# A change to a kernel

A Trainium2 kernel in raw Bass for eight cores. Each change is traced through the code before it is run; then its result is given, and at the end why.

## The inputs

From the reference program:

~~~python
kernel_name = 'mk_decoder_preln_d2_seqx_r2_6e9c13'
~~~

The reference program's inputs, by name, type and shape, before any split over the cores:

~~~text
x: float32 [8, 100, 512]
ctx_768: float32 [8, 722, 384]
L0_attn_time_decay: float32 [512]
L0_attn_time_first: float32 [512]
L0_attn_w_tk: float32 [512, 512]
L0_attn_w_tv: float32 [512, 512]
L0_attn_w_tr: float32 [512, 512]
L0_attn_w_ck: float32 [512, 2048]
L0_attn_w_cv: float32 [2048, 512]
L0_attn_w_cr: float32 [512, 512]
L0_attn_ln1_g: float32 [512]
L0_attn_ln1_b: float32 [512]
L0_attn_ln2_g: float32 [512]
L0_attn_ln2_b: float32 [512]
L0_attn_mix_k: float32 [1, 1, 512]
L0_attn_mix_v: float32 [1, 1, 512]
L0_attn_mix_r: float32 [1, 1, 512]
L0_attn_cmix_k: float32 [1, 1, 512]
L0_attn_cmix_r: float32 [1, 1, 512]
L0_xattn_Wq: float32 [512, 512]
L0_xattn_bq: float32 [512]
L0_xattn_Wk: float32 [384, 512]
L0_xattn_bk: float32 [512]
L0_xattn_Wv: float32 [384, 512]
L0_xattn_bv: float32 [512]
L0_xattn_Wo: float32 [512, 512]
L0_xattn_bo: float32 [512]
L0_ffn_centroids: float32 [8, 512]
L0_ffn_W1: float32 [8, 512, 2048]
L0_ffn_b1: float32 [8, 2048]
L0_ffn_W2: float32 [8, 2048, 512]
L0_ffn_b2: float32 [8, 512]
L1_attn_weight_q: float32 [512, 512]
L1_attn_weight_k: float32 [512, 512]
L1_attn_weight_v: float32 [512, 512]
L1_attn_theta: float32 [512]
L1_xattn_Wq: float32 [512, 1024]
L1_xattn_Wk: float32 [384, 1024]
L1_xattn_Wv: float32 [384, 1024]
L1_xattn_Wo: float32 [1024, 512]
L1_xattn_bo: float32 [512]
L1_ffn_qweights: int32 [6, 512, 512]
L1_ffn_scales: float32 [6, 512, 32]
L1_ffn_biases: float32 [6, 512]
L1_ffn_lora_a: float32 [6, 32, 512]
L1_ffn_lora_b: float32 [6, 512, 32]
L1_ffn_ln_gamma: float32 [3, 512]
L1_ffn_ln_beta: float32 [3, 512]
~~~

## The kernel

This version passes the check below. Parts that the changes do not touch are left out, as marked.

~~~python
from contextlib import ExitStack
import concourse.bass as bass
from concourse import mybir
from concourse.alu_op_type import AluOpType as ALU
F32, F32R, I32 = mybir.dt.float32, mybir.dt.float32r, mybir.dt.int32
ACT = mybir.ActivationFunctionType
AX = mybir.AxisListType
CORES = 8
P = 128
B, S, C = 8, 100, 512
KC = C // P
NKV, CKV = 722, 384
KX = CKV // P
KH = NKV // 2
KPARTS = (slice(0, KH + KH % 2), slice(KH + KH % 2, NKV))
# ... lines 16 to 19 left out
E = 8
NJ = FF // C
LAYERS = 6
GROUP, RANK = 16, 32
EPS, NEG_INF, CLAMP = 1e-5, -1e38, 1e4
# ... lines 25 to 57 left out
def places():
    at = [b % RING for b in range(len(STREAM))]
    after = [b - RING for b in range(len(STREAM))]
    last = {("scale", 1): ("w", "xWq0"), ("q", 2): ("w", "xWq1"), ("scale", 2): ("scale", 0), ("q", 3): ("scale", 1),
# ... lines 62 to 69 left out
class Steps:
    def __init__(self, eng, sem):
        self.eng, self.sem, self.n = eng, sem, 0
# ... lines 73 to 75 left out
    def settle(self):
        self.eng.wait_ge(self.sem, self.n)
class Core:
    def __init__(self, nc, ctx, d):
        self.nc, self.d, self.ctx = nc, d, ctx
        self.sems = {}
        self.ps = ctx.enter_context(nc.psum_tensor("ps", [P, 8, 512], F32))
        sb = lambda n, shape, dt=F32: ctx.enter_context(nc.sbuf_tensor(n, shape, dt))
        self.sb = sb
        self.x = sb("x", [S, C])
        self.u = sb("u", [S, C])
        self.xn = sb("xn", [S, C])
        self.stat = sb("stat", [S, 6])
        self.mv = sb("mv", [S, 2])
        self.rstd = sb("rstd", [S, 1])
        self.power = sb("power", [S, 1])
        self.par = sb("par", [P, N_PARAMS])
        self.ident = sb("ident", [P, P])
        (self.ctx_t,), (self.ctx_low,) = self.shared([("ctx_t", [P, KX, NKV], F32)], [("ctx_low", [P, KX, NKV], F32R)])
        self.xt = sb("xt", [P, KC, S])
        self.xp = sb("xp", [P, 2, KC, S], F32R)
        self.nmax = sb("nmax", [S, PROBS, 1])
        self.bound = sb("bound", [S, PROBS, 1])
        self.low_clamp = sb("low_clamp", [S, 1])
        self.own_rows = sb("own_rows", [P, 2])
        self.rec = sb("rec", [S, H])
        self.rec_t = sb("rec_t", [H, S])
        self.bo_row = sb("bo_row", [S, C])
        (self.ring,), (self.ring_low,) = self.shared([("ring", [P, RING, KC, C], F32)], [("ring_low", [P, RING, KC, C], F32R)])
        self.load = [self.sem(f"block_load{i}") for i in range(RING)]
        self.loads = []
        seen = [0] * RING
        for b, (kind, _) in enumerate(STREAM):
            seen[PLACE[b]] += 16 * (KC if kind == "scale" else 1)
            self.loads.append(seen[PLACE[b]])
        self.norms = 0
        self.free = {}
    def shared(self, *all_wanted):
        sets = []
        for wanted in all_wanted:
            with ExitStack() as st:
                sets.append([st.enter_context(self.nc.sbuf_tensor(n, shape, dt)) for n, shape, dt in wanted])
        size = max(sum(-(-4 * np_prod(s[1:]) // 64) * 64 for _, s, _ in wanted) for wanted in all_wanted)
        self.sb(all_wanted[0][0][0] + "_space", [P, size // 4])
        return sets
    def sem(self, name):
        if name not in self.sems:
            self.sems[name] = self.ctx.enter_context(self.nc.semaphore(name))
        return self.sems[name]
    def col(self, name, i=0, n=1):
        return self.par[:, COL[name] + i:COL[name] + i + n]
    def slot(self, b):
        return self.ring[:, PLACE[b]]
    def wait_block(self, eng, b):
        eng.wait_ge(self.load[PLACE[b]], self.loads[b])
    def load_block(self, sp, b):
# ... lines 132 to 134 left out
        sem, d = self.load[PLACE[b]], self.d
        if kind == "w":
            sp.dma_start(self.slot(b), d["w"][d["w_at"][what]].rearrange("p (k n) -> p k n", n=C)).then_inc(sem, 16)
        elif kind == "kv":
            sp.dma_start(self.slot(b)[:, 0:KX], d["kv"][d["kv_at"][what]].rearrange("p (k n) -> p k n", n=C)).then_inc(sem, 16)
        elif kind == "q":
            sp.dma_start(self.slot(b).bitcast(I32), d["qw"][what].rearrange("p (k n) -> p k n", n=C)).then_inc(sem, 16)
        else:
            n = P // GROUP
            for k in range(KC):
                part = d["scales"][what, n * k:n * k + n, :].unsqueeze(1).to_broadcast([n, GROUP, C])
                sp.dma_start(self.slot(b)[:, k], part).then_inc(sem, 16)
def spread(cols, n=S):
    return cols.unsqueeze(2).to_broadcast([cols.shape[0], cols.shape[1], n])
def norm(m, dve, own, src, dst, eps=EPS):
    m.norms += 1
    own(dve.bn_stats(m.stat[:, :], src))
    own.settle()
    own(dve.bn_aggr(m.mv[:, :], m.stat[:, :]))
    own.settle()
    dve.tensor_scalar(m.mv[:, 1:2], m.mv[:, 1:2], eps, None, ALU.add).then_inc(m.sem("norm_var"), 1)
    dve.wait_ge(m.sem("norm_rstd"), m.norms)
    return dve.tensor_scalar(dst, src, m.mv[:, 0:1], m.rstd[:, 0:1], ALU.subtract, ALU.mult)
# ... lines 158 to 163 left out
def to_channels(m, pe, src, bank, chunks=KC):
    for k in range(chunks):
        last = pe.transpose(m.ps[:, bank, k * S:(k + 1) * S], src[:, k * P:(k + 1) * P], m.ident[0:S, 0:S])
    return last
def turned(m, bank, chunks=KC):
    return m.ps[:, bank, 0:chunks * S].rearrange("p (k s) -> p k s", s=S)
def linear_channels(m, pe, b, src, bank):
    m.wait_block(pe, b)
    for c in range(KC):
        for k in range(KC):
            last = pe.matmul(m.ps[:, bank, c * S:(c + 1) * S], m.slot(b)[:, k, c * P:(c + 1) * P], src[:, k, :],
                             start=k == 0, stop=k == KC - 1)
    return last
def linear_tokens(m, pe, b, src, bank, start=True, stop=True):
    m.wait_block(pe, b)
    for k in range(KC):
        last = pe.matmul(m.ps[0:S, bank, :], src[:, k, :], m.slot(b)[:, k, :], start=start and k == 0, stop=stop and k == KC - 1)
    return last
def mix_tokens(m, dve, own, h, step, wanted, done):
# ... lines 183 to 185 left out
    for to, mix in wanted:
        for k in range(KC):
            dve.scalar_tensor_tensor(to[:, k], step[:, k], m.col(mix, k), h[:, k, 0:S], ALU.mult, ALU.add).then_inc(m.sem(done), 1)
class TimeMix:
    def __init__(self, m, sb, mixes, state):
        self.m = m
        self.h = sb("tm_h", [P, KC, S + 1])
        self.a, self.b = mixes
        self.k, self.v, self.r, self.mx, self.qq, self.aa, self.t, self.f, self.top = state
        self.blocks = [AT["w", n] for n in ("w_tk", "w_tv", "w_tr")]
        for i, b in enumerate(self.blocks):
            m.free[b] = (m.sem("tm_mm"), i + 1)
    def tensor(self, pe, beside):
        m = self.m
        pe.wait_ge(m.sem("const_load"), 16)
        keep_warm(m, pe, 7, 8)
        pe.wait_ge(m.sem("tm_norm"), 1)
        to_channels(m, pe, m.xn, 3).then_inc(m.sem("tm_turn"), 1)
# ... lines 204 to 209 left out
    def tensor_back(self, pe):
        m = self.m
        pe.wait_ge(m.sem("tm_ry"), 1)
        for k in range(KC):
            last = pe.transpose(m.ps[0:S, 3, k * P:(k + 1) * P], self.a[:, 0, k, :], m.ident[:, :])
        last.then_inc(m.sem("tm_back"), 1)
    def scalar(self, act, beside):
# ... lines 217 to 221 left out
        act.activation(self.v[:, :, :], turned(m, 1), ACT.Copy).then_inc(m.sem("tm_v"), 1)
# ... lines 223 to 229 left out
        act.activation(self.r[:, :, :], turned(m, 2), ACT.Exp, scale=-1.0).then_inc(m.sem("tm_v"), 1)
# ... lines 231 to 234 left out
    def vector(self, dve, own):
# ... lines 236 to 243 left out
        norm(m, dve, own, m.u[:, :], m.xn[:, :]).then_inc(m.sem("tm_norm"), 1)
# ... lines 245 to 302 left out
        own(dve.tensor_tensor(f[:, 0], f[:, 0], f[:, 1], ALU.add))
        own.settle()
        dve.wait_ge(m.sem("tm_mm"), 3)
        dve.tensor_tensor(self.a[:, 0], f[:, 0], top[:, :, :], ALU.mult).then_inc(m.sem("tm_ry"), 1)
        dve.wait_ge(m.sem("tm_back"), 1)
        own(dve.tensor_tensor(m.u[:, :], m.ps[0:S, 3, :], m.u[:, :], ALU.add))
        own.settle()
class WideMLP:
    A_BANK, T_BANK, Y_BANK = 0, 2, 4
    def __init__(self, m, name, experts, pairs, bufs, relu, plain=None):
        self.m, self.name, self.experts, self.pairs, self.relu, self.plain = m, name, experts, pairs, relu, plain
        self.n = experts * NJ
        self.whole = 2 if relu else 0
        self.fast = list(range(self.n)) if relu else [0, self.n - 2, self.n - 1]
        self.lag = 2 if relu else 3
        self.order = mlp_order(experts)
        self.index = {o: i for i, o in enumerate(self.order)}
        self.raw = [AT["w", (name, second, s)] for second, s in self.order]
        self.hs, self.hb, self.hg, self.hp = bufs
        for i, b in enumerate(self.raw):
            m.free[b] = (self.sem("a_mm"), i + 1) if i < self.whole else self.split(i)
    def sem(self, n):
        return self.m.sem(f"{self.name}_{n}")
# ... lines 326 to 330 left out
    def pair(self, i):
# ... lines 332 to 335 left out
    def high(self, act, i, part=slice(0, KC)):
        m = self.m
        if part.start == 0:
# ... lines 339 to 341 left out
        ins = act.activation(self.pair(i)[:, 0, part], m.slot(self.raw[i])[:, part], ACT.Copy)
        if part.stop == KC:
            ins.then_inc(self.split(i, "high")[0], 1)
    def low(self, eng, i):
        m = self.m
        eng.wait_ge(*self.split(i, "high"))
        eng.tensor_tensor(self.pair(i)[:, 1], m.slot(self.raw[i]), self.pair(i)[:, 0].bitcast(F32),
                          ALU.subtract).then_inc(self.split(i)[0], 1)
    def product(self, pe, bank, src, i, start, stop):
        if i < self.whole:
            return linear_tokens(self.m, pe, self.raw[i], self.plain, bank, start, stop)
# ... lines 353 to 355 left out
        w = self.pair(i)
        for k in range(KC):
            for a, b in ((0, 0), (1, 0), (0, 1)):
                last = pe.matmul(self.m.ps[0:S, bank, :], src[:, a, k, :], w[:, b, k, :], start=start and k == 0 and a == b,
                                 stop=stop and k == KC - 1 and b == 1)
        return last
    def tensor(self, pe, beside):
        m, n = self.m, self.n
        for s in range(-2, n + self.lag - 2):
# ... lines 365 to 369 left out
            if 0 <= s + 1 < n:
# ... lines 371 to 374 left out
                to_channels(m, pe, self.hs[:, t % 2], self.T_BANK + t % 2).then_inc(self.sem("turn"), 1)
            beside(s)
            b = s - self.lag + 2
            if b >= 0:
# ... lines 379 to 382 left out
                self.product(pe, self.Y_BANK + e % 2, self.hp[:, b % 2], self.index[1, b], j == 0, j == NJ - 1
                             ).then_inc(self.sem("b_mm"), 1)
    def evac(self, act, t):
# ... lines 386 to 389 left out
        act.activation(self.hs[:, t % 2], m.ps[0:S, self.A_BANK + t % 2, :], ACT.Relu if self.relu else ACT.Copy
                       ).then_inc(self.sem("evac"), 1)
    def activate(self, act, t):
# ... lines 393 to 395 left out
        if self.relu:
            act.wait_ge(self.sem("turn"), t + 1)
            act.activation(self.hb[:, t % 2], turned(m, self.T_BANK + t % 2), ACT.Square).then_inc(self.sem("hb"), 1)
        else:
            act.wait_ge(self.sem("hb"), t + 1)
            act.activation(self.hg[:, t % 2], self.hb[:, t % 2], ACT.Gelu).then_inc(self.sem("hg"), 1)
        if t in self.fast:
            self.round(act, t)
    def round(self, act, t):
# ... lines 405 to 407 left out
        if t in self.fast:
            ins = act.activation(self.hp[:, t % 2, 0], self.hidden(t), ACT.Copy)
        else:
            ins = act.activation(self.hp[:, t % 2, 0], self.hb[:, t % 2], ACT.Gelu)
# ... lines 412 to 435 left out
    def vector(self, dve, finish, beside):
# ... lines 437 to 439 left out
        def bias(t):
# ... lines 441 to 443 left out
            dve.tensor_tensor(self.hb[:, t % 2], turned(m, self.T_BANK + t % 2), spread(m.col("b1", t * KC, KC)),
                              ALU.add).then_inc(self.sem("hb"), 1)
        for s in range(-1, n):
            t = s + 1
            if s == 0:
                bias(t)
# ... lines 450 to 452 left out
            if s != 0 and t < n:
                bias(t)
# ... lines 455 to 471 left out
def split_tokens_scalar(m, act, src, ready, name):
    act.wait_ge(*ready)
    act.activation(m.xp[:, 0], src, ACT.Copy).then_inc(m.sem(f"{name}_x_high"), 1)
# ... lines 475 to 507 left out
class ChannelMix:
    GATE_BANK = 5
    def __init__(self, m, sb, tm, mlp):
        self.m, self.mlp = m, mlp
        self.h, self.a, self.b = tm.h, tm.a, tm.b
        self.gate = m.o[:, 0:C]
        self.t = m.xn
        self.cr = AT["w", "w_cr"]
        m.free[self.cr] = (m.sem("cm_cr"), 1)
    def tensor(self, pe, ahead):
        m = self.m
        pe.wait_ge(m.sem("cm_norm"), 1)
        to_channels(m, pe, m.xn, 3).then_inc(m.sem("cm_turn"), 1)
# ... lines 521 to 528 left out
    def scalar(self, act, ahead):
# ... lines 530 to 532 left out
        def gate():
            act.wait_ge(m.sem("cm_cr"), 1)
            act.wait_ge(m.sem("L0_x_low"), 1)
            act.activation(self.gate, m.ps[0:S, self.GATE_BANK, :], ACT.Exp, scale=-1.0).then_inc(m.sem("cm_exp"), 1)
        self.mlp.scalar(act, gate)
    def vector(self, dve, own):
        m = self.m
        norm(m, dve, own, m.u[:, :], m.xn[:, :]).then_inc(m.sem("cm_norm"), 1)
        own(dve.tensor_tensor(m.x[:, :], m.x[:, :], m.u[:, :], ALU.add))
        dve.wait_ge(m.sem("cm_turn"), 1)
        for k in range(KC):
            own(dve.tensor_scalar(self.h[:, k, 1:], m.ps[:, 3, k * S:(k + 1) * S], m.col("ln2_g", k), m.col("ln2_b", k),
                                  ALU.mult, ALU.add))
# ... lines 546 to 548 left out
        def gate():
            dve.wait_ge(m.sem("cm_exp"), 1)
            own(dve.tensor_scalar(self.gate, self.gate, 1.0, None, ALU.add))
            own.settle()
            own(dve.reciprocal(self.gate, self.gate))
            own.settle()
        def finish(e):
            dve.wait_ge(m.sem("L0_b_mm"), NJ)
            own(dve.tensor_tensor(self.t[:, :], m.ps[0:S, WideMLP.Y_BANK, :], self.gate, ALU.mult))
            own.settle()
            own(dve.tensor_tensor(m.x[:, :], m.x[:, :], self.t[:, :], ALU.add))
            own.settle()
        self.mlp.vector(dve, finish, gate)
class KeysValues:
    def __init__(self, m, name, D, wk, wv, kt, vv, bias, banks, high=None):
        self.banks, self.highs = banks, high
        self.m, self.name, self.D, self.kt, self.vv, self.bias = m, name, D, kt, vv, bias
        self.w = wk + wv
        KG = 2 * KC
        self.groups = [("k", i, i, g) for i in range(len(wk)) for g in range(KG)]
        self.keys = len(self.groups)
        self.groups += [("v", i, len(wk) + i, r) for i in range(len(wv)) for r in range(KVC)]
        self.done = [max(g + 1 for g, group in enumerate(self.groups) if group[2] == b) for b in range(len(self.w))]
        for b, block in enumerate(self.w):
            m.free[block] = (m.sem(f"{name}_kv_mm"), self.done[b])
    def last_use(self, bank):
        return max([g + 1 for g in range(len(self.groups)) if self.banks[g % len(self.banks)] == bank], default=1)
    def rows(self, r):
        return P if r < KVC - 1 else KVR
    def high(self, act, b):
# ... lines 579 to 582 left out
        act.activation(self.highs[:, b % 2], m.slot(self.w[b])[:, 0:KX], ACT.Copy).then_inc(m.sem(f"{self.name}_w_high"), 1)
    def low(self, dve, b):
        m = self.m
        dve.wait_ge(m.sem(f"{self.name}_w_high"), b + 1)
        dve.tensor_tensor(m.ring_low[:, PLACE[self.w[b]], 0:KX], m.slot(self.w[b])[:, 0:KX], self.highs[:, b % 2].bitcast(F32),
                          ALU.subtract).then_inc(m.sem(f"{self.name}_w_low"), 1)
    def tensor(self, pe, lo, hi):
# ... lines 590 to 594 left out
        for g in range(lo, hi):
# ... lines 596 to 599 left out
            bank = self.banks[g % n]
# ... lines 601 to 604 left out
            else:
# ... lines 606 to 608 left out
                w, ctx = (m.slot(self.w[b]),), (m.ctx_t,)
                passes = ((0, 0),)
            for k in range(KX):
                for pw, pc in passes:
                    first, final = k == 0 and (pw, pc) == passes[0], k == KX - 1 and (pw, pc) == passes[-1]
                    if what == "k":
                        n, c = divmod(j, KC)
                        part = KPARTS[n]
                        last = pe.matmul(m.ps[:, bank, 0:part.stop - part.start], w[pw][:, k, c * P:(c + 1) * P], ctx[pc][:, k, part],
                                         start=first, stop=final)
                    else:
                        last = pe.matmul(m.ps[0:self.rows(j), bank, :], ctx[pc][:, k, j * P:j * P + self.rows(j)], w[pw][:, k, :],
                                         start=first, stop=final)
            last.then_inc(m.sem(f"{self.name}_kv_mm"), 1)
    def scalar(self, act, lo, hi):
        m = self.m
        for g in range(lo, hi):
            what, i, _, j = self.groups[g]
            act.wait_ge(m.sem(f"{self.name}_kv_mm"), g + 1)
            bank = self.banks[g % len(self.banks)]
            if what == "k":
                n, c = divmod(j, KC)
                part = KPARTS[n]
                to, of = self.kt[:, i * KC + c, part], m.ps[:, bank, 0:part.stop - part.start]
                if self.bias:
                    ins = act.activation(to, of, ACT.Identity, bias=m.col("bk", c))
                else:
                    ins = act.activation(to, of, ACT.Copy)
            else:
                if g == self.keys:
                    act.wait_ge(m.sem(f"{self.name}_pad"), 1)
                hs, n = C // self.D, self.rows(j)
                ins = act.activation(self.vv[0:n, j, i * hs:(i + 1) * hs, :],
                                     m.ps[0:n, bank, :].rearrange("p (h d) -> p h d", d=self.D), ACT.Copy)
# ... lines 643 to 645 left out
class Attention:
    S_BANK, T_BANK, O_BANK = 0, 4, 7
    N = H // 2
    TURNS = (slice(0, 5), slice(5, 10), slice(10, 2 * KVC))
    def __init__(self, m, name, D, kv, clip, pick, bufs):
        self.m, self.name, self.D, self.kv, self.clip, self.pick = m, name, D, kv, clip, pick
        self.pr, self.pt, self.ot, self.qh = bufs
        self.slots = self.pr.shape[1]
        self.width = KPARTS[0].stop if clip else KH
        self.parts = H * D // C
    def sem(self, n):
        return self.m.sem(f"{self.name}_{n}")
# ... lines 658 to 664 left out
    def slot(self, p, j):
        return (2 * p + j) % self.slots
    def probs(self, p, j):
        return self.pr[:, self.slot(p, j), 0:NKV]
    def nmax(self, p, j):
        return self.m.nmax[:, self.slot(p, j)]
# ... lines 671 to 679 left out
    def tensor(self, pe, fill):
        m, D = self.m, self.D
        pe.wait_ge(m.sem("probs_pad"), 1)
        def score(p):
# ... lines 684 to 687 left out
            for n, part in enumerate((slice(0, self.width), slice(self.width, NKV))):
                for j in range(2):
                    rows = slice(j * P // 2, (j + 1) * P // 2)
                    last = pe.matmul(self.scores(j)[:, n, 0:part.stop - part.start], self.qh[rows, p, :], self.kv.kt[rows, c, part],
                                     start=True, stop=True)
                    if n == 1:
                        last.then_inc(self.sem("s_mm"), 1)
        def turn(p):
            for b, part in enumerate(self.TURNS):
                if p >= 1:
                    pe.wait_ge(*self.copied(p - 1, b))
                for t in range(part.start, part.stop):
# ... lines 700 to 702 left out
                    at = (t - part.start) * S
                    last = pe.transpose(m.ps[:, self.T_BANK + b, at:at + S], self.pr[:, self.slot(p, j), k * P:(k + 1) * P],
                                        m.ident[0:S, 0:S])
                last.then_inc(self.sem("turn"), 1)
        def out(p):
# ... lines 708 to 712 left out
            for k in range(KVC):
                for j in range(2):
                    r = at + j * P // 2
                    last = pe.matmul(m.ps[r:r + D, self.O_BANK, c * S:(c + 1) * S], self.kv.vv[:, k, self.head(p, j), :],
                                     self.pt[:, j * KVC + k, :], start=k == 0, stop=k == KVC - 1)
            last.then_inc(self.sem("o_mm"), 1)
# ... lines 719 to 735 left out
        pe.transpose(m.ps[0:H, self.S_BANK + 2, 0:S], m.rec[:, :], m.ident[0:S, 0:S]).then_inc(self.sem("rec_turn"), 1)
# ... lines 737 to 739 left out
        for c in range(self.parts * KC):
            last = pe.matmul(m.ps[:, self.S_BANK + c // KC, (c % KC) * S:(c % KC + 1) * S], self.pick[:, c, :], m.rec_t[:, :],
                             start=True, stop=True)
        last.then_inc(self.sem("spread_mm"), 1)
        out(self.N - 1)
    def turned_bank(self, eng, p, b):
        part = self.TURNS[b]
        eng.wait_ge(self.sem("turn"), len(self.TURNS) * p + b + 1)
        return (self.pt[:, part, :].rearrange("p k s -> p (k s)"), self.m.ps[:, self.T_BANK + b, 0:(part.stop - part.start) * S])
    def scalar(self, act, extra=None):
        m = self.m
        def evac(p, b):
            to, of = self.turned_bank(act, p, b)
            act.activation(to, of, ACT.Copy).then_inc(self.sem("pt_act"), 1)
        def bounds(p):
            act.wait_ge(self.sem("scores"), 2 * p + 2)
            part = slice(self.slot(p, 0), self.slot(p, 0) + 2)
            act.activation(m.bound[:, part, 0], m.nmax[:, part, 0], ACT.Exp, bias=m.low_clamp[:, :]).then_inc(self.sem("bound"), 1)
        def exp(p, j):
            row = self.probs(p, j)
            if self.clip:
                act.activation(row, row, ACT.Exp, bias=self.nmax(p, j), scale=-1.0).then_inc(self.sem("exp"), 1)
            else:
                act.wait_ge(self.sem("scores"), 2 * p + j + 1)
                act.activation(row, row, ACT.Exp, bias=self.nmax(p, j), scale=-1.0, accum_out=self.sums(p, j)
# ... lines 765 to 786 left out
        for i in range(self.parts):
            act.wait_ge(self.sem("spread_mm"), 1)
            act.activation(self.qh[:, i * KC:(i + 1) * KC], turned(m, self.S_BANK + i), ACT.Copy).then_inc(self.sem("spread"), 1)
    def vector(self, dve, own, extra=None):
        m = self.m
        def fetch(p, j):
# ... lines 793 to 795 left out
            least, op = (-CLAMP, ALU.max) if self.clip else (1.0, ALU.mult)
            to = self.pr[:, self.slot(p, j), 0:2 * self.width].rearrange("s (n k) -> s n k", n=2)
            dve.tensor_scalar(to, self.scores(j), least, None, op, ALU.min, accum_out=self.nmax(p, j)
                              ).then_inc(self.sem("scores"), 1)
        def clip(p, j):
            dve.wait_ge(self.sem("exp"), 2 * p + j + 1)
            row = self.probs(p, j)
            dve.tensor_scalar(row, row, m.bound[:, self.slot(p, j)], None, ALU.max, ALU.add, accum_out=self.sums(p, j)
# ... lines 804 to 810 left out
        for i in range(self.N + 1):
# ... lines 812 to 820 left out
            if not self.clip:
                if i == KC + 1:
                    dve.wait_ge(self.sem("o_mm"), KC)
                    dve.tensor_copy(self.ot[:, 0:KC], turned(m, self.O_BANK)).then_inc(self.sem("half"), 1)
# ... lines 825 to 830 left out
        if not self.clip:
            dve.wait_ge(self.sem("half"), 1)
            dve.wait_ge(self.sem("spread"), 1)
            dve.tensor_tensor(self.ot[:, 0:KC], self.ot[:, 0:KC], self.qh[:, 0:KC], ALU.mult).then_inc(self.sem("ot"), 1)
        part = slice((self.parts - 1) * KC, self.parts * KC)
        dve.wait_ge(self.sem("o_mm"), self.N)
        dve.wait_ge(self.sem("spread"), self.parts)
        ins = dve.tensor_tensor(self.ot[:, part], turned(m, self.O_BANK), self.qh[:, part], ALU.mult)
        if self.clip:
            own(ins)
            own.settle()
            ins = dve.tensor_tensor(self.ot[:, part], self.ot[:, part], spread(m.col("bv", 0, KC)), ALU.add)
        ins.then_inc(self.sem("ot"), 1)
class CrossAttention:
    def __init__(self, m, name, D, wq, wo, kv, biases, pick, bufs):
        self.m, self.name, self.D, self.wq, self.wo, self.biases = m, name, D, wq, wo, biases
        self.core = Attention(m, name, D, kv, biases, pick, bufs)
        self.qh, self.ot = self.core.qh, self.core.ot
        self.q_banks = (7,) if biases else (7, 6)
        self.parts = len(wq)
        for i in range(self.parts):
            m.free[wq[i]] = (self.sem("q_mm"), i + 1)
            m.free[wo[i]] = (self.sem("out_mm"), i + 1)
    def sem(self, n):
        return self.m.sem(f"{self.name}_{n}")
    def tensor(self, pe, fill):
        m = self.m
        pe.wait_ge(self.sem("norm"), 1)
        to_channels(m, pe, m.xn, 3).then_inc(self.sem("x_turn"), 1)
        fill(0)
        pe.wait_ge(self.sem("xt"), 1)
        for i, b in enumerate(self.wq):
            pe.wait_ge(self.sem("kv"), self.core.kv.last_use(self.q_banks[i]))
            linear_channels(m, pe, b, m.xt, self.q_banks[i]).then_inc(self.sem("q_mm"), 1)
# ... lines 865 to 869 left out
    def scalar(self, act, fill, extra):
        m = self.m
        act.wait_ge(self.sem("x_turn"), 1)
        act.activation(m.xt[:, :, :], turned(m, 3), ACT.Copy).then_inc(self.sem("xt"), 1)
        fill()
        self.core.scalar(act, extra)
    def vector(self, dve, own, extra=None, beside_query=None, beside_out=None):
        m = self.m
        norm(m, dve, own, m.x[:, :], m.xn[:, :]).then_inc(self.sem("norm"), 1)
# ... lines 879 to 881 left out
        own(dve.tensor_tensor(m.x[:, :], m.x[:, :], m.bo_row[:, :], ALU.add))
        if self.biases:
            own32 = m.col("own32", 0, 4)
            own(dve.scalar_tensor_tensor(m.own_rows[:, :], own32[:, 0:2], -1.0, own32[:, 2:4], ALU.mult, ALU.subtract))
            own.settle()
        for i in range(self.parts):
            dve.wait_ge(self.sem("q_mm"), i + 1)
            q = turned(m, self.q_banks[i])
            if self.biases:
                own(dve.memset(self.core.spare(), CLAMP))
                for p in range(2 * KC):
                    c, v = divmod(p, 2)
                    dve.tensor_scalar(self.qh[:, p, :], q[:, c, :], m.col("bq", c), m.own_rows[:, v:v + 1], ALU.add, ALU.mult
                                      ).then_inc(self.sem("q"), 1)
            else:
                dve.tensor_scalar(self.qh[:, i * KC:(i + 1) * KC, :], q, -self.D ** -0.5, None, ALU.mult).then_inc(self.sem("q"), 1)
# ... lines 898 to 901 left out
        own(dve.tensor_tensor(m.x[:, :], m.ps[0:S, 3, :], m.x[:, :], ALU.add))
        own.settle()
class Experts:
    def __init__(self, m, sb, mlp):
        self.m, self.mlp = m, mlp
        self.cen = sb("cen", [P, KC, E])
        self.b2 = sb("b2", [E, C])
        self.before = sb("before", [S, E, E])
        self.sc, self.rank = (sb(n, [S, E]) for n in ("gate_sc", "gate_rank"))
        self.cmp, self.eq = (sb(n, [S, E, E]) for n in ("gate_cmp", "gate_eq"))
        self.den = sb("gate_den", [S, 1])
        self.gt = sb("gate_t", [E, S])
# ... lines 914 to 917 left out
        sp.dma_start(self.before[:, :, :], m.d["before"]).then_inc(m.sem("gate_load"), 16)
    def tensor(self, pe):
        m = self.m
        pe.wait_ge(m.sem("moe_norm"), 1)
        to_channels(m, pe, m.xn, 3).then_inc(m.sem("moe_x_turn"), 1)
# ... lines 923 to 925 left out
        for k in range(KC):
            last = pe.matmul(m.ps[0:S, 7, 0:E], m.xt[:, k, :], self.cen[:, k, :], start=k == 0, stop=k == KC - 1)
        last.then_inc(m.sem("gate_mm"), 1)
        pe.wait_ge(m.sem("moe_x_low"), 1)
        def biases(s):
            if s == 2:
                pe.wait_ge(m.sem("gates"), 1)
                pe.transpose(m.ps[0:E, 7, 0:S], self.rank[:, :], m.ident[0:S, 0:S]).then_inc(m.sem("gate_mm"), 1)
            elif s == 4:
# ... lines 935 to 937 left out
    def scalar(self, act):
        m = self.m
        split_tokens_scalar(m, act, turned(m, 3), (m.sem("moe_x_turn"), 1), "moe")
        act.activation(m.xt[:, :, :], turned(m, 3), ACT.Copy).then_inc(m.sem("moe_xt"), 1)
        act.wait_ge(m.sem("gate_mm"), 1)
        act.activation(self.sc[:, :], m.ps[0:S, 7, 0:E], ACT.Exp, scale=-1.0).then_inc(m.sem("gate_exp"), 1)
        act.wait_ge(m.sem("a_exp"), H)
        act.activation(m.nmax[:, 0], m.low_clamp[:, :], ACT.Gelu)
# ... lines 946 to 951 left out
    def vector(self, dve, own, at_end):
        m = self.m
        norm(m, dve, own, m.x[:, :], m.xn[:, :]).then_inc(m.sem("moe_norm"), 1)
        dve.wait_ge(m.sem("moe_xt"), 1)
        split_tokens_vector(m, dve, m.xt[:, :, :], "moe")
        sc, rank = self.sc, self.rank
        def step(ins):
            own(ins)
            own.settle()
        dve.wait_ge(m.sem("gate_load"), 48)
        dve.wait_ge(m.sem("gate_exp"), 1)
        step(dve.tensor_scalar(sc[:, :], sc[:, :], 1.0, None, ALU.add))
# ... lines 964 to 968 left out
        step(dve.tensor_tensor(self.eq[:, :, :], self.eq[:, :, :], self.before[:, :, :], ALU.mult))
        step(dve.tensor_tensor(self.cmp[:, :, :], self.cmp[:, :, :], self.eq[:, :, :], ALU.add))
        step(dve.tensor_reduce(rank[:, :], self.cmp[:, :, :], AX.X, ALU.add))
        step(dve.tensor_scalar(rank[:, :], rank[:, :], 1.5, None, ALU.is_lt))
        step(dve.tensor_tensor(rank[:, :], rank[:, :], sc[:, :], ALU.mult))
        step(dve.tensor_reduce(self.den[:, :], rank[:, :], AX.X, ALU.add))
        step(dve.reciprocal(self.den[:, :], self.den[:, :]))
        dve.tensor_scalar(rank[:, :], rank[:, :], self.den[:, 0:1], None, ALU.mult).then_inc(m.sem("gates"), 1)
        def biases(s):
# ... lines 978 to 980 left out
            elif s == 4:
                dve.wait_ge(m.sem("gate_mm"), 3)
                step(dve.tensor_tensor(m.x[:, :], m.ps[0:S, 6, :], m.x[:, :], ALU.add))
        def finish(e):
# ... lines 985 to 989 left out
            dve.scalar_tensor_tensor(m.x[:, :], m.ps[0:S, WideMLP.Y_BANK + e % 2, :], rank[:, e:e + 1], m.x[:, :],
                                     ALU.mult, ALU.add).then_inc(m.sem("moe_y"), 1)
        self.mlp.vector(dve, finish, biases)
        dve.wait_ge(m.sem("moe_y"), E)
class Retention:
    def __init__(self, m, sb, q, k):
        self.m, self.q, self.k = m, q, k
        self.theta = sb("theta", [P, KC])
        self.decay = sb("decay", [S, S])
        self.st = sb("ret_s", [S, S])
        self.blocks = [AT["w", n] for n in ("rq", "rk", "rv")]
        for i, b in enumerate(self.blocks):
            m.free[b] = (m.sem("ret_mm"), i + 1)
    def sync(self, sp):
        sp.dma_start(self.decay[:, :], self.m.d["decay"]).then_inc(self.m.sem("decay_load"), 16)
    def tensor(self, pe, between):
# ... lines 1006 to 1008 left out
        to_channels(m, pe, m.xn, 3).then_inc(m.sem("ret_turn"), 1)
        between(pe, 1)
        pe.wait_ge(m.sem("ret_xt"), 1)
        for i, b in enumerate(self.blocks[0:2]):
            linear_channels(m, pe, b, m.xt, i).then_inc(m.sem("ret_mm"), 1)
        linear_tokens(m, pe, self.blocks[2], m.xt, 2).then_inc(m.sem("ret_mm"), 1)
        between(pe, 2)
        pe.wait_ge(m.sem("ret_qk"), 2)
        for k in range(KC):
            last = pe.matmul(m.ps[0:S, 3, 0:S], self.k[:, k, :], self.q[:, k, :], start=k == 0, stop=k == KC - 1)
        last.then_inc(m.sem("ret_s_mm"), 1)
        between(pe, 3)
        pe.wait_ge(m.sem("ret_s"), 1)
        pe.wait_ge(m.sem("ret_v"), 1)
        pe.matmul(m.ps[0:S, 0, :], self.st[:, :], m.o[:, 0:C], start=True, stop=True).then_inc(m.sem("ret_o_mm"), 1)
        between(pe, 4)
    def scalar(self, act, between):
        m = self.m
        act.activation(self.theta[:, :], m.col("theta", 0, KC), ACT.Exp, scale=0.0).then_inc(m.sem("ret_theta"), 1)
        between(0)
        act.wait_ge(m.sem("ret_turn"), 1)
        act.activation(m.xt[:, :, :], turned(m, 3), ACT.Copy).then_inc(m.sem("ret_xt"), 1)
        between(1)
        act.wait_ge(m.sem("ret_mm"), 3)
        act.activation(m.o[:, 0:C], m.ps[0:S, 2, :], ACT.Copy).then_inc(m.sem("ret_v"), 1)
    def vector(self, dve, own, after_norm):
        m = self.m
        norm(m, dve, own, m.x[:, :], m.xn[:, :]).then_inc(m.sem("ret_norm"), 1)
        after_norm()
        dve.wait_ge(m.sem("ret_theta"), 1)
        for i, to in enumerate((self.q, self.k)):
            dve.wait_ge(m.sem("ret_mm"), i + 1)
            dve.tensor_tensor(to[:, :, :], turned(m, i), spread(self.theta[:, :]), ALU.mult).then_inc(m.sem("ret_qk"), 1)
        dve.wait_ge(m.sem("decay_load"), 16)
        dve.wait_ge(m.sem("ret_s_mm"), 1)
        dve.tensor_tensor(self.st[:, :], m.ps[0:S, 3, 0:S], self.decay[:, :], ALU.mult).then_inc(m.sem("ret_s"), 1)
        dve.wait_ge(m.sem("ret_o_mm"), 1)
        own(dve.tensor_tensor(m.x[:, :], m.ps[0:S, 0, :], m.x[:, :], ALU.add))
        own.settle()
class Quantised:
# ... lines 1049 to 1056 stand in the diff
            m.free[self.q[i]] = (m.sem("f_mm"), i + 1)
            m.free[self.s[i]] = self.weighted(i)
    def sync(self, sp):
        m = self.m
        sp.wait_ge(m.sem("a_out_mm"), 1)
        sp.wait_ge(m.sem("moe_b_mm"), E * NJ)
        sp.dma_start(self.la[:, :, :, :], m.d["lora_a"]).then_inc(m.sem("lora_load"), 16)
        for j in range(KC):
            sp.dma_start(self.lb[j * RANK:(j + 1) * RANK], m.d["lora_b"][0:RANK]).then_inc(m.sem("lora_load"), 16)
    def sync_bias(self, sp, keys_values):
# ... lines 1067 to 1072 stand in the diff
        m.wait_block(dve, self.s[i])
        q = m.slot(self.q[i])
        dve.scalar_tensor_tensor(q, q.bitcast(I32), 7.5, m.slot(self.s[i]), ALU.subtract, ALU.mult).then_inc(m.sem("f_weight_dve"), 1)
    def weight_pool(self, pool, own, i):
        m = self.m
        m.wait_block(pool, self.q[i])
        q = m.slot(self.q[i])
        own(pool.tensor_scalar(q, q.bitcast(I32), 7.5, None, ALU.subtract))
        m.wait_block(pool, self.s[i])
        own.settle()
        pool.tensor_tensor(q, q, m.slot(self.s[i]), ALU.mult).then_inc(m.sem("f_weight"), 1)
    def weighted(self, i):
        return (self.m.sem("f_weight_dve"), 1) if i == self.OWN else (self.m.sem("f_weight"), i + (i < self.OWN))
    def turn_factors(self, pe):
        m = self.m
        pe.wait_ge(m.sem("lora_load"), 16 * (KC + 1))
        for i in range(LAYERS):
            last = pe.transpose(m.ps[:, 1 + i // KC, i % KC * P:(i % KC + 1) * P],
                                self.la[:, i].rearrange("p j r -> p (j r)"), m.ident[:, :])
            if i in (KC - 1, LAYERS - 1):
# ... lines 1093 to 1098 stand in the diff
            dve.tensor_copy(self.la_t[:, lo:lo + n], m.ps[:, 1 + b, 0:n * P].rearrange("p (i k) -> p i k", k=P)
                            ).then_inc(m.sem("f_factor"), 1)
    def add(self, dve, i):
        m = self.m
        dve.wait_ge(*self.weighted(i))
        dve.wait_ge(m.sem("f_delta"), i + 1)
        for k in range(KC):
            w = m.slot(self.q[i])[:, k]
            dve.scalar_tensor_tensor(w, m.ps[:, self.D_BANK + k, :], self.HALF, w, ALU.mult, ALU.add).then_inc(m.sem("f_sum"), 1)
    def delta(self, pe, i):
        m = self.m
        if i > 0:
            pe.wait_ge(m.sem("f_sum"), KC * i)
        for j in range(KC):
            rows = slice(j * RANK, (j + 1) * RANK)
            last = pe.matmul(m.ps[:, self.D_BANK + j, :], self.la_t[rows, i, :], self.lb[rows, i, :], start=True, stop=True)
# ... lines 1115 to 1182 stand in the diff
        sb = m.sb
        (pairs,), (kt1, vv1) = m.shared([("pairs", [P, PAIRS, 2, KC, C], F32R)],
                                      [("kt1", [P, 2 * KC, NKV], F32), ("vv1", [P, KVC, H, 64], F32)])
        (kt0, vv0), (lb, m.ctx_high) = m.shared([("kt0", [P, KC, NKV], F32), ("vv0", [P, KVC, H, 32], F32)],
                                                [("lb", [P, LAYERS, C], F32), ("ctx_high", [P, KX, NKV], F32R)])
        scans = [(n, [P, KC, S], F32) for n in ("tm_k", "tm_v", "tm_r")]
        scans += [(n, [P, KC, S + 1], F32) for n in ("wkv_m", "wkv_q", "wkv_a")]
# ... lines 1190 to 1206 stand in the diff
        x0 = CrossAttention(m, "a", 32, [AT["w", "Wq"]], [AT["w", "Wo"]], kv0, True, pick,
                            (pr0, pt0, ot0, qh0))
        moe = Experts(m, sb, WideMLP(m, "moe", E, pairs, hidden, False))
        ret = Retention(m, sb, ret_q, ret_k)
# ... lines 1211 to 1217 stand in the diff
        def heads_load(sp, i):
            sp.dma_start(m.bo_row[:, :], d["bo"][i:i + 1].to_broadcast([S, C])).then_inc(m.sem(f"bo_load{i}"), 16)
            sp.dma_start(pick[:, 0:(i + 1) * KC], d[f"pick{i}"]).then_inc(m.sem(f"pick_load{i}"), 16)
        with nc.Block() as block:
            @block.sync
            def _(sp):
                sp.dma_start(m.x[:, :], d["x"]).then_inc(m.sem("x_load"), 16)
                sp.dma_start(m.ident[:, :], d["ident"]).then_inc(m.sem("const_load"), 16)
                sp.dma_start(m.par[:, :], d["params"]).then_inc(m.sem("param_load"), 16)
                m.load_block(sp, AT["w", "w_tk"])
                m.load_block(sp, AT["w", "w_tv"])
                sp.dma_start(m.ctx_t[:, :, KPARTS[0]], d["ctx"][:, :, KPARTS[0]]).then_inc(m.sem("ctx_load0"), 16)
                m.load_block(sp, AT["kv", "Wk"])
                m.load_block(sp, AT["w", "w_tr"])
                sp.dma_start(m.ctx_t[:, :, KPARTS[1]], d["ctx"][:, :, KPARTS[1]]).then_inc(m.sem("ctx_load1"), 16)
                for b in range(AT["kv", "Wk"] + 1, RING):
                    m.load_block(sp, b)
                heads_load(sp, 0)
                moe.sync(sp)
                ret.sync(sp)
                after = AT["kv", "xWv1"]
                for b in range(RING, len(STREAM)):
                    m.load_block(sp, b)
                    if b == after:
                        sp.wait_ge(m.sem("a_out_mm"), 1)
                        heads_load(sp, 1)
                        ffn.sync(sp)
                    if b == AT["scale", 1]:
                        ffn.sync_bias(sp, (m.sem("b_kv_mm"), N1))
                sp.wait_ge(m.sem("f_out"), 1)
                sp.dma_start(d["out"], m.x[:, :]).then_inc(m.sem("store"), 16)
                sp.wait_ge(m.sem("store"), 16)
            @block.tensor
            def _(pe):
                tm.tensor(pe, lambda: kv0.tensor(pe, 0, 2))
# ... lines 1253 to 1262 left out
                def beside(i):
                    if i == 0:
                        ffn.turn_factors(pe)
# ... lines 1266 to 1270 left out
                ffn.tensor(pe)
            @block.scalar
            def _(act):
# ... lines 1274 to 1301 left out
                ffn.scalar(act)
            @block.gpsimd
            def _(pool):
# ... lines 1305 to 1315 left out
                def split_context(t):
# ... lines 1317 to 1319 left out
                    if low:
                        own.settle()
# ... lines 1322 to 1329 left out
                for i in range(ffn.OWN):
                    ffn.weight_pool(pool, own, i)
                inverse_deviation(m, pool, 8)
                inverse_deviation(m, pool, 9)
                ffn.weight_pool(pool, own, 4)
                inverse_deviation(m, pool, 10)
                ffn.weight_pool(pool, own, 5)
                inverse_deviation(m, pool, 11)
            @block.vector
            def _(dve):
                own = Steps(dve, m.sem("dve_own"))
                dve.memset(m.low_clamp[:, :], -CLAMP).then_inc(m.sem("low_clamp"), 1)
                dve.memset(one[:, :], ffn.HALF).then_inc(m.sem("f_one"), 1)
# ... lines 1343 to 1351 left out
                x1.vector(dve, own, None, lambda: ffn.factors(dve), lambda: ffn.weight(dve, ffn.OWN))
                ffn.vector(dve, own)
# ... lines 1354 to 1358 left out
def kernel(**inputs):
# ... lines 1360 to 1365 left out
    def tile(w):
        return w.reshape(-1, P, C).transpose(1, 0, 2).reshape(P, -1)
# ... lines 1368 to 1372 left out
    par |= {"theta": a[R1 + "theta"], "gamma": a[F1 + "ln_gamma"], "beta": a[F1 + "ln_beta"], "b1": a[F0 + "b1"]}
    named = {n: a[L0 + n] for n in ("w_tk", "w_tv", "w_tr", "w_cr")} | {n: a[X0 + n] for n in ("Wq", "Wk", "Wv", "Wo")}
    named |= {"rq": a[R1 + "weight_q"], "rk": a[R1 + "weight_k"], "rv": a[R1 + "weight_v"]}
    for i in range(2):
        part = slice(i * C, (i + 1) * C)
        named |= {f"x{n}{i}": a[X1 + n][:, part] for n in ("Wq", "Wk", "Wv")} | {f"xWo{i}": a[X1 + "Wo"][part]}
    def block(what):
# ... lines 1380 to 1383 left out
        part = slice(j * C, (j + 1) * C)
        first, last = (a[L0 + "w_ck"], a[L0 + "w_cv"]) if name == "L0" else (a[F0 + "W1"][e], a[F0 + "W2"][e])
        return tile(last[part] if second else first[:, part])
# ... lines 1387 to 1393 left out
    arrays |= {
        "params": np.concatenate([cols(par[n]) for n, _ in PARAMS], axis=1),
        "ident": np.eye(P, dtype=np.float32),
# ... lines 1397 to 1403 left out
        "qw": np.stack([tile(a[F1 + "qweights"][i].T) for i in range(LAYERS)]),
        "scales": a[F1 + "scales"].transpose(0, 2, 1),
        "lora_a": a[F1 + "lora_a"].reshape(LAYERS, RANK, KC, P).transpose(3, 0, 2, 1),
        "lora_b": np.concatenate([a[F1 + "lora_b"].transpose(2, 0, 1), a[F1 + "biases"][None]]),
    }
    arrays = {n: np.ascontiguousarray(v) for n, v in arrays.items()}
    own = [{"x": np.ascontiguousarray(a["x"][c]),
            "ctx": np.ascontiguousarray(a["ctx_768"][c].reshape(NKV, KX, P).transpose(2, 1, 0))} for c in range(CORES)]
# ... lines 1412 to 1414 left out
    d["out"] = nc.dram_tensor("out_x", (S, C), F32, kind="ExternalOutput").ap()
# ... lines 1416 to 1419 left out
~~~

## The check

Each version is built for the chip and then run in the instruction-level simulator with its race detector on. The run must end, and the outputs must be finite and agree with the reference within bounds. A version can fail by a data race, a semaphore race, a deadlock, NaN or inf, wrong values, a read of memory that it has not written, or a refusal by the build. The simulator fills memory that was never written with NaN and refuses most reads of bytes that still belong to an earlier tile.

## Change 1, to the kernel above

~~~diff
--- before.py
+++ after.py
@@ -1049,8 +1049,9 @@
     HALF = 7.5
     Y_BANK, T_BANK, D_BANK = 0, 3, 4
     OWN = 3
-    def __init__(self, m, la, la_t, lb, bias, one):
+    def __init__(self, m, la, la_t, lb, bias, one, xg, bias_t, own):
         self.m, self.la, self.la_t, self.lb, self.bias, self.one = m, la, la_t, lb, bias, one
+        self.xg, self.bias_t, self.own = xg, bias_t, own
         self.q = [AT["q", i] for i in range(LAYERS)]
         self.s = [AT["scale", i] for i in range(LAYERS)]
         for i in range(LAYERS):
@@ -1067,6 +1068,8 @@
         m = self.m
         sp.wait_ge(*keys_values)
         sp.dma_start(self.bias[:, :, :], m.d["lora_b"][RANK:RANK + 1]).then_inc(m.sem("bias_load"), 16)
+        for i in range(2):
+            sp.dma_start(self.bias_t[:, i, :], m.d["lora_b"][RANK, 2 * i + 1].rearrange("(k p) -> k p", p=P)).then_inc(m.sem("bias_load"), 16)
     def weight(self, dve, i):
         m = self.m
         m.wait_block(dve, self.q[i])
@@ -1093,6 +1096,8 @@
                 last.then_inc(m.sem("f_factor_mm"), 1)
     def factors(self, dve):
         m = self.m
+        dve.wait_ge(m.sem("const_load"), 16)
+        dve.tensor_scalar(self.own[:, :, :], spread(m.ident[0:KC, 0:KC]), self.HALF, None, ALU.mult).then_inc(m.sem("f_one"), 1)
         for b, lo in enumerate(range(0, LAYERS, KC)):
             n = min(KC, LAYERS - lo)
             dve.wait_ge(m.sem("f_factor_mm"), len(range(0, LAYERS, KC)))
@@ -1115,68 +1120,86 @@
         last.then_inc(m.sem("f_delta"), 1)
     def bank(self, i):
         return self.m.ps[0:S, self.Y_BANK + i % 3, :]
+    def in_channels(self, i):
+        return i % 2 == 1 and i < LAYERS - 1
     def tensor(self, pe):
         m = self.m
+        def part(i, c):
+            return m.ps[:, self.Y_BANK + i % 3, c * S:(c + 1) * S]
         def biases(i):
-            pe.matmul(self.bank(i), self.one[:, :], self.bias[:, i, :], start=True, stop=False)
-        pe.wait_ge(m.sem("f_one"), 1)
-        pe.wait_ge(m.sem("bias_load"), 16)
+            if self.in_channels(i):
+                pe.matmul(m.ps[:, self.Y_BANK + i % 3, 0:KC * S], self.bias_t[:, i // 2, :], self.own[:, :, :], start=True, stop=False)
+            else:
+                pe.matmul(self.bank(i), self.one[:, :], self.bias[:, i, :], start=True, stop=False)
+        pe.wait_ge(m.sem("f_one"), 2)
+        pe.wait_ge(m.sem("bias_load"), 48)
         self.delta(pe, 0)
         biases(0)
         keep_warm(m, pe, self.Y_BANK + 1, 4)
         for i in range(LAYERS):
             even = i % 2 == 0
-            if even:
-                pe.wait_ge(m.sem("f_h"), i // 2 + 1)
-                to_channels(m, pe, m.xn if i == 0 else m.u, self.T_BANK).then_inc(m.sem("f_turn"), 1)
+            if i == 0:
+                pe.wait_ge(m.sem("f_h"), 1)
+                to_channels(m, pe, m.xn, self.T_BANK).then_inc(m.sem("f_turn"), 1)
+                pe.wait_ge(m.sem("f_xt"), 1)
+            elif even:
                 pe.wait_ge(m.sem("f_xt"), i // 2 + 1)
             else:
                 pe.wait_ge(m.sem("f_norm"), i // 2 + 1)
                 to_channels(m, pe, m.xn, self.T_BANK).then_inc(m.sem("f_turn"), 1)
+            x = m.xt if even else self.xg
             for k in range(KC):
                 if not even:
                     pe.wait_ge(m.sem("f_gelu"), KC * (i // 2) + k + 1)
                 pe.wait_ge(m.sem("f_sum"), KC * i + k + 1)
-                last = pe.matmul(self.bank(i), m.xt[:, k, :], m.slot(self.q[i])[:, k, :], start=False, stop=k == KC - 1)
+                w, stop = m.slot(self.q[i])[:, k], k == KC - 1
+                if self.in_channels(i):
+                    for c in range(KC):
+                        last = pe.matmul(part(i, c), w[:, c * P:(c + 1) * P], x[:, k, :], start=False,
+                                         stop=stop and c == KC - 1)
+                else:
+                    last = pe.matmul(self.bank(i), x[:, k, :], w, start=False, stop=stop)
             last.then_inc(m.sem("f_mm"), 1)
             if i + 1 < LAYERS:
                 self.delta(pe, i + 1)
+            if i == LAYERS - 2:
+                for k in range(KC):
+                    last = pe.transpose(self.bank(i + 2)[:, k * P:(k + 1) * P], m.xt[:, k, :], m.ident[:, :])
+                last.then_inc(m.sem("f_back"), 1)
             if even:
                 for b in range(i + 1, min(i + 3, LAYERS)):
                     biases(b)
     def scalar(self, act):
         m = self.m
-        for i in range(LAYERS):
-            act.wait_ge(m.sem("f_turn"), i + 1)
-            if i % 2 == 0:
-                act.activation(m.xt[:, :, :], turned(m, self.T_BANK), ACT.Copy).then_inc(m.sem("f_xt"), 1)
-            else:
-                for k in range(KC):
-                    g = (i // 2) * KC + k
-                    act.activation(m.xt[:, k, :], m.ps[:, self.T_BANK, k * S:(k + 1) * S], ACT.Gelu, scale=m.col("gamma", g),
-                                   bias=m.col("beta", g)).then_inc(m.sem("f_gelu"), 1)
+        act.wait_ge(m.sem("f_turn"), 1)
+        act.activation(m.xt[:, :, :], turned(m, self.T_BANK), ACT.Copy).then_inc(m.sem("f_xt"), 1)
+        for pair in range(LAYERS // 2):
+            act.wait_ge(m.sem("f_turn"), pair + 2)
+            for k in range(KC):
+                g = pair * KC + k
+                act.activation(self.xg[:, k, :], m.ps[:, self.T_BANK, k * S:(k + 1) * S], ACT.Gelu, scale=m.col("gamma", g),
+                               bias=m.col("beta", g)).then_inc(m.sem("f_gelu"), 1)
     def vector(self, dve, own):
         m = self.m
         norm(m, dve, own, m.x[:, :], m.xn[:, :]).then_inc(m.sem("f_h"), 1)
         self.add(dve, 0)
-        dve.wait_ge(m.sem("f_h"), 1)
-        own(dve.tensor_copy(m.u[:, :], m.xn[:, :]))
-        own.settle()
         for i in range(LAYERS):
-            bank = self.bank(i)
             dve.wait_ge(m.sem("f_mm"), i + 1)
             if i % 2 == 0:
-                norm(m, dve, own, bank, m.xn[:, :], EPS * self.HALF ** 2).then_inc(m.sem("f_norm"), 1)
+                norm(m, dve, own, self.bank(i), m.xn[:, :], EPS * self.HALF ** 2).then_inc(m.sem("f_norm"), 1)
                 self.add(dve, i + 1)
                 if i == LAYERS - 2:
-                    own(dve.tensor_tensor(m.x[:, :], m.x[:, :], m.u[:, :], ALU.add))
+                    dve.wait_ge(m.sem("f_back"), 1)
+                    own(dve.tensor_tensor(m.x[:, :], self.bank(i + 2), m.x[:, :], ALU.add))
                     own.settle()
-            elif i < LAYERS - 1:
-                dve.scalar_tensor_tensor(m.u[:, :], bank, 1 / self.HALF, m.u[:, :], ALU.mult, ALU.add).then_inc(m.sem("f_h"), 1)
+            elif self.in_channels(i):
+                dve.wait_ge(m.sem("f_xt"), i // 2 + 1)
+                dve.scalar_tensor_tensor(m.xt[:, :, :], turned(m, self.Y_BANK + i % 3), 1 / self.HALF, m.xt[:, :, :],
+                                         ALU.mult, ALU.add).then_inc(m.sem("f_xt"), 1)
                 self.add(dve, i + 1)
-                dve.wait_ge(m.sem("f_h"), i // 2 + 2)
             else:
-                dve.scalar_tensor_tensor(m.x[:, :], bank, 1 / self.HALF, m.x[:, :], ALU.mult, ALU.add).then_inc(m.sem("f_out"), 1)
+                dve.scalar_tensor_tensor(m.x[:, :], self.bank(i), 1 / self.HALF, m.x[:, :], ALU.mult, ALU.add
+                                         ).then_inc(m.sem("f_out"), 1)
 def build(nc, d):
     with ExitStack() as ctx:
         m = Core(nc, ctx, d)
@@ -1190,17 +1213,19 @@
         scans += [(n, [P, 2, KC, S], F32) for n in ("wkv_t", "wkv_f")] + [("wkv_top", [P, KC, S], F32)]
         state, (pr0,), (pr1, pt1) = m.shared(scans, [("pr0", [S, PROBS, KVC * P], F32)],
                                              [("pr1", [S, 4, KVC * P], F32), ("pt1", [P, 2 * KVC, S], F32)])
-        mixes, (ot0, qh0, pt0), (ot1, qh1), (m.o, ret_q, ret_k) = m.shared(
+        mixes, (ot0, qh0, pt0), (ot1, qh1), (m.o, ret_q, ret_k), (xg,) = m.shared(
             [(n, [P, 3, KC, S], F32) for n in ("tm_a", "tm_b")],
             [("ot0", [P, KC, S], F32), ("qh0", [P, 2 * KC, S], F32), ("pt0", [P, 2 * KVC, S], F32)],
             [("ot1", [P, 2 * KC, S], F32), ("qh1", [P, 2 * KC, S], F32)],
-            [("o", [S, C], F32), ("ret_q", [P, KC, S], F32), ("ret_k", [P, KC, S], F32)])
+            [("o", [S, C], F32), ("ret_q", [P, KC, S], F32), ("ret_k", [P, KC, S], F32)],
+            [("xg", [P, KC, S], F32)])
         hidden, (kv_high, la), (bias, la_t) = m.shared([("hs", [S, 2, C], F32), ("hb", [P, 2, KC, S], F32), ("hg", [P, 2, KC, S], F32),
                                        ("hp", [P, 2, 2, KC, S], F32R)],
                                       [("kv_high", [P, 2, KX, C], F32R), ("la", [P, LAYERS, KC, RANK], F32)],
                                       [("bias", [P, LAYERS, C], F32), ("la_t", [P, LAYERS, P], F32)])
         pick = sb("pick", [H, 2 * KC, P])
         one = sb("one", [1, S])
+        bias_t, own_chunk = sb("bias_t", [KC, 2, P]), sb("own_chunk", [KC, KC, S])
         tm = TimeMix(m, sb, mixes, state)
         cmix = ChannelMix(m, sb, tm, NarrowMLP(m, "L0", 1, pairs, hidden, True, mixes[0][:, 1]))
         kv0 = KeysValues(m, "a", 32, [AT["kv", "Wk"]], [AT["kv", "Wv"]], kt0, vv0, True, (6, 5, 7))
@@ -1211,7 +1236,7 @@
         kv1 = KeysValues(m, "b", 64, [AT["kv", f"xWk{i}"] for i in range(2)], [AT["kv", f"xWv{i}"] for i in range(2)], kt1, vv1, False, (6, 7, 4, 5), kv_high)
         x1 = CrossAttention(m, "b", 64, [AT["w", f"xWq{i}"] for i in range(2)], [AT["w", f"xWo{i}"] for i in range(2)], kv1, False, pick,
                             (pr1, pt1, ot1, qh1))
-        ffn = Quantised(m, la, la_t, lb, bias[0:1], one)
+        ffn = Quantised(m, la, la_t, lb, bias[0:1], one, xg, bias_t, own_chunk)
         HALVES = slice(0, KC // 2), slice(KC // 2, KC)
         N0, N1 = len(kv0.groups), len(kv1.groups)
         CUTS = (0, 3, 4, 6, 8, N1 - 4)
~~~

### Trace

1. The hunks in order.
- `Quantised.__init__` gains `xg`, `bias_t` and `own`.
- `sync_bias` adds two DMAs into `bias_t[:, i, :]`, each adding 16 to `bias_load`.
- `factors` writes `own` from `ident` and increments `f_one`.
- `tensor`, `scalar` and `vector` put layers 1 and 3 in channel layout. The residual moves from `m.u` to `m.xt`, GELU output goes to `xg`, `f_xt` replaces later `f_h` values, and a back transpose goes into `bank(i + 2)` with `f_back`.
- `build` adds `xg` to the shared mixes space, and new tensors `bias_t` [4, 2, 128] and `own_chunk` [4, 4, 100].

2. Bias loads. `lora_b` is built as [RANK+1, LAYERS, C], with row RANK holding the biases. `m.d["lora_b"][RANK, 2 * i + 1]` is thus the 512 biases of layers 1 and 3, and "(k p) -> k p" makes [4, 128], the shape of `bias_t[:, i, :]`. The tensor matmul picks `i // 2`, which is 0 for layer 1 and 1 for layer 3. `bias_load` reaches 16 + 2·16 = 48, and PE waits for 48. Can an early partial count satisfy it? The Trainium skill's DMA page warns of sharing a semaphore between transfers in flight, but 48 is the total of all three, so it is reached only when all have landed.

3. The `own` tile. `spread(m.ident[0:KC, 0:KC])` is [4, 4, 100], equal to `own_chunk`. It is read after `const_load` >= 16, which the single `ident` DMA supplies. The entry is 7.5 where row equals chunk, else 0. `f_one` has two increments, the `one` memset and this one, both on DVE, and `pe.wait_ge(m.sem("f_one"), 2)` needs both. `factors` runs inside `x1.vector`, before `ffn.vector`, and the PE wait sits in `ffn.tensor`, so no cycle arises from it.

4. The channel bias matmul. The stationary is [4, 128], the moving [4, 4, 100] with 400 columns, the output `ps[:, bank, 0:400]`. The value is 7.5 · bias[c·128 + p] at column c·100 + s, the same factor that `one` gives. 400 fp32 values fit a 512-value bank. Is a three-dimensional moving operand against a two-dimensional output refused? Counts agree at 400, and the operand is a start address with steps and counts. The builder's own shape check is not printed, so this remains a small doubt only.

5. Accumulation in layers 1 and 3. The bias matmul has `start=True` over 128 partitions and all 400 columns of bank 1 (i=1) or bank 0 (i=3). The sixteen following matmuls have `start=False`, so each adds into its own columns. No second start falls into the bank before the read. `stop` is set only on k=3, c=3; the PSUM page says last_mm has no observable effect. Stationary `w[:, c*P:(c+1)*P]` is [128, 128], moving `xg[:, k, :]` is [128, 100], output [128, 100]: the form of `linear_channels`. The result is right.

6. `f_xt` and the residual. ACT writes `xt` after `f_turn` 1 and makes `f_xt` 1. Layer 0 waits for 1. DVE at i=1 waits `f_mm` 2 and `f_xt` 1, updates `xt` and makes it 2; layer 2 waits for `2 // 2 + 1` = 2. DVE at i=3 waits `f_mm` 4 and `f_xt` 2, and makes it 3; layer 4 waits for 3. Could DVE's increment meet the wait meant for ACT's? DVE itself waits for 1 first, so ACT's increment always precedes. Layer 0's PE reads of `xt` finish before `f_mm` 2, and layer 2's before `f_mm` 4, since matmuls complete in order. The in-place update is therefore ordered against them.

7. `xn`, `xg` and bank 3. `f_turn` counts 1 at i=0, then 2, 3, 4 at i=1, 3, 5; ACT waits for `pair + 2` = 2, 3, 4. Before overwriting bank 3 at i=1, PE has waited `f_xt` 1; at i=3 it has waited `f_gelu` 4, at i=5 `f_gelu` 8. GELU of pair 1 overwrites `xg` only after `f_turn` 3, which follows layer 1's reads on PE. `xn` is rewritten at i=0 after `f_mm` 1, behind its first transpose, and at i=2 after `f_mm` 3, behind the i=1 transpose. The removed `u` copy and its `f_h` waits leave no reader of `u` in this class.

8. The place of `xg`. It takes 1600 bytes at the start of the shared space, over half of `ot1`. The last user there is the PE out-projection of `x1`. ACT's first `xg` write waits for `f_turn` 2, incremented by PE after those matmuls. DVE's writes to `ot1` precede them through the `ot` wait that the projection needs. The earlier sets (mixes, `ot0`, `m.o`) belong to earlier phases. The space's maximum is unchanged.

9. Y banks. At i=0 the biases go to banks 1 and 2, with `keep_warm` on bank 1 earlier in PE order. At i=2 they go to banks 0 and 1. Bank 0's last DVE read is norm 0, bank 1's the update at i=1; PE has waited `f_xt` 2, incremented by that later DVE operation. At i=4 bank 2 is restarted; its norm ended with `f_norm` 2, which PE awaited at i=3. No bank is read while PE writes it.

10. Back transpose. At i=4, `bank(6)` is bank 0, rows 0 to 99. Its former content, layer 3, was read by DVE before `f_xt` 3, awaited at layer 4. Input `xt[:, k, :]` is [128, 100], identity 128×128, output [100, 128] at column 128k: the form used in `tensor_back`. Is there a cycle with DVE? DVE goes norm 4, then `add(5)` needing `f_delta` 6, then `f_back`. PE issues `delta(5)` (waiting `f_sum` 20, met by `add(4)`), then the transposes, then the bias of layer 5 and `f_norm` 3. Every wait looks backward. DVE adds bank 0 and `x`, one PSUM input, settles, and the final update uses bank 2 after `f_mm` 6.

11. DVE statistics. There are still four norms, matching `inverse_deviation` 8 to 11. `stat` reuse follows `own.settle()`. `mv` reuse at i=0 is ordered by `f_h`, PE and `f_mm` 1; at later even layers by `f_norm`, PE and `f_mm`.

12. Space grows by 1024 + 1600 bytes per partition. RING, PAIRS and N_PARAMS are in lines left out, so a total cannot be formed.

13. Weighing: no fault is found in values, counts or ordering. The riskiest new access is the in-place DVE update of `xt`, closed by `dve.wait_ge(m.sem("f_mm"), i + 1)` together with the `f_xt` wait. What remains is the shape form of the bias matmul and unseen space. The forecast is a pass.

Verdict before the run: it passes the check (chance of passing: 84 in 100).

### Result

The version passed the check. It also gave the right result on a Trainium2 chip.

## Why change 1 passed

A near version failed with a data race:

~~~text
PsumBankConflict: PSUM bank conflict (core 0): PE WRITE(ps) and the earlier DVE READ(ps) both use PSUM bank 3, partitions 0-31, and nothing orders them: the earlier instruction is DVE instruction #374 and engine PE is only synchronized with DVE instructions through #369.
Prior Instruction I-4686 : DVE TensorTensor wait:S[f_back]>=1 out=[dt.float32@x_set:[[512, 100], [1, 512]]] in=[dt.float32@ps_set+1536:[[4096, 100], [1, 512]], dt.float32@x_set:[[512, 100], [1, 512]]] op=AluOpType.add  update:S[dve_own]++1
[cut]
~~~

From that version to this one:

~~~diff
--- before.py
+++ after.py
@@ -1165,5 +1165,5 @@
             if i == LAYERS - 2:
                 for k in range(KC):
-                    last = pe.transpose(m.ps[0:S, self.T_BANK, k * P:(k + 1) * P], m.xt[:, k, :], m.ident[:, :])
+                    last = pe.transpose(self.bank(i + 2)[:, k * P:(k + 1) * P], m.xt[:, k, :], m.ident[:, :])
                 last.then_inc(m.sem("f_back"), 1)
             if even:
@@ -1191,5 +1191,5 @@
                 if i == LAYERS - 2:
                     dve.wait_ge(m.sem("f_back"), 1)
-                    own(dve.tensor_tensor(m.x[:, :], m.ps[0:S, self.T_BANK, :], m.x[:, :], ALU.add))
+                    own(dve.tensor_tensor(m.x[:, :], self.bank(i + 2), m.x[:, :], ALU.add))
                     own.settle()
             elif self.in_channels(i):
~~~

The easiest place to break was the bank of the back transpose, which DVE reads late. At i = 4 DVE raises `f_norm` to 3, runs `self.add(dve, i + 1)`, waits for `f_back`, and only then adds the transposed residual to `m.x`. PE needs only `f_norm` 3 to go on to `to_channels(m, pe, m.xn, self.T_BANK)` for layer 5, which writes bank 3.

The near version put the back transpose in `self.T_BANK`, the same bank 3. Its message fits: the DVE read is #374 and PE is synchronized only through #369. Counting back over the four `f_sum` instructions of `add(5)`, #369 is the norm's last instruction, the one that raises `f_norm` to 3. The printed part does not name the PE write, but after the back transpose the only PE write to bank 3 in the code is layer 5's `to_channels`.

The passing version uses `self.bank(i + 2)`, bank 6 % 3 = 0. After that transpose PE writes only bank 2 (layer 5's bias and matmuls) and bank 3, so DVE's late read of bank 0 has no later writer. Bank 0's former content, layer 3, was read before `f_xt` 3, which PE awaited.

The deciding rule is the PSUM page's: TensorE writes and VectorE reads of one bank and quadrant must be ordered. The message reports a breach of it.

The trace in hindsight. The forecast was right. Steps 9 and 10 decided it: bank(6) is bank 0, and layer 3's read of it comes before `f_xt` 3. Step 10 checks what came before the transpose but never says outright that no PE write to bank 0 follows it. That is supplied only by step 9's list, whose last entry is bank 2 at i = 4, together with step 7's bank 3. The pass settles step 4's doubt about the three-dimensional moving operand against a two-dimensional output, and step 12's unformed space total. Step 12 rested on left-out lines.

To carry over. When a change adds a late DVE read of a PSUM bank, find the next PE write to that bank and check that the semaphore value PE awaits is raised by that read, by a later compute instruction of DVE, or behind a wait or an explicit drain that covers the read, not by an earlier instruction of the same engine.
